# A change to a kernel

A Trainium2 kernel in raw Bass. Each change is traced through the code before it is run; then its result is given, and at the end why.

## The inputs

From the reference program:

~~~python
kernel_name = 'mk_flamingo_gated_d4_seqx_r4_0b0c73'
~~~

The reference program's inputs, by name, type and shape:

~~~text
x: float32 [2, 512, 512]
ctx_2048: float32 [2, 1024, 512]
mask_BxS2_ff1: float32 [2, 1024]
mask_BxS2_ik0: int32 [2, 1024]
g_xattn: float32 [4]
g_ffn: float32 [4]
L0_xattn_Wq: float32 [512, 512]
L0_xattn_bq: float32 [512]
L0_xattn_Wk: float32 [512, 512]
L0_xattn_bk: float32 [512]
L0_xattn_Wv: float32 [512, 512]
L0_xattn_bv: float32 [512]
L0_xattn_Wqf: float32 [64, 32]
L0_xattn_Wkf: float32 [64, 32]
L0_xattn_Wo: float32 [512, 512]
L0_xattn_bo: float32 [512]
L0_ffn_W_up: float32 [2048, 512]
L0_ffn_W_gate: float32 [2048, 512]
L0_ffn_W_down: float32 [512, 2048]
L1_xattn_Wq: float32 [512, 512]
L1_xattn_bq: float32 [512]
L1_xattn_Wk: float32 [512, 512]
L1_xattn_bk: float32 [512]
L1_xattn_Wv: float32 [512, 512]
L1_xattn_bv: float32 [512]
L1_xattn_Wo: float32 [512, 512]
L1_xattn_bo: float32 [512]
L1_xattn_ln_gamma: float32 [512]
L1_xattn_ln_beta: float32 [512]
L1_xattn_residual_scale: float32 []
L1_ffn_Wq: float32 [512, 512]
L1_ffn_keys: float32 [4, 128, 2, 64]
L1_ffn_e_down: float32 [4096, 512]
L1_ffn_e_up: float32 [4096, 512]
L2_xattn_wq: float32 [512, 512]
L2_xattn_bq: float32 [512]
L2_xattn_wkv: float32 [1024, 512]
L2_xattn_bkv: float32 [1024]
L2_xattn_wp: float32 [512, 512]
L2_xattn_bp: float32 [512]
L2_ffn_w_gate: float32 [512, 8]
L2_ffn_wi_0: float32 [8, 512, 256]
L2_ffn_wi_1: float32 [8, 512, 256]
L2_ffn_wo: float32 [8, 256, 512]
L3_xattn_Wq: float32 [512, 512]
L3_xattn_bq: float32 [512]
L3_xattn_Wk: float32 [512, 512]
L3_xattn_bk: float32 [512]
L3_xattn_Wv: float32 [512, 512]
L3_xattn_bv: float32 [512]
L3_xattn_Wo: float32 [512, 512]
L3_xattn_bo: float32 [512]
L3_ffn_gate_w: float32 [8, 512]
L3_ffn_shared_gate_w: float32 [1, 512]
L3_ffn_shared_gate_up_w: float32 [2816, 512]
L3_ffn_shared_down_w: float32 [512, 1408]
L3_ffn_w13: float32 [8, 704, 512]
L3_ffn_w2: float32 [8, 512, 352]
~~~

## The kernel

This version passes the check below. Parts that the changes do not touch are left out, as marked.

~~~python
import math
from contextlib import ExitStack, contextmanager
import concourse.bass as bass
from concourse import mybir
F32 = mybir.dt.float32
F32R = mybir.dt.float32r
U32 = mybir.dt.uint32
I32 = mybir.dt.int32
ALU = mybir.AluOpType
ACT = mybir.ActivationFunctionType
AX_X = mybir.AxisListType.X
P = 128
D = 512
DC = D // P
BATCH = 2
SEQ = 512
CTX = 1024
TOK = BATCH * SEQ
TILES = TOK // P
HALF = 512
HALVES = TOK // HALF
EPS_LN = 1e-5
EPS_TERNARY = 1e-8
NK = 128
PEER_HEADS = 4
KEY_ROWS = 32
class Env:
    def __init__(self, nc, stack, io):
        self.nc, self.stack, self.io = nc, stack, io
        self.prefix = ""
    def sem(self, name):
        return self.nc.alloc_semaphore(name=f"{self.prefix}_{name}")
def setup_block(env):
    nc, io = env.nc, env.io
    env.prefix = "setup"
# ... lines 36 to 64 left out
    env.prefix = "store"
# ... lines 66 to 71 left out
def norm_block(env, name, split=None, quantised=False, load_context=False):
    nc = env.nc
    env.prefix = f"{name}_norm"
# ... lines 75 to 77 left out
    with ExitStack() as local:
# ... lines 79 to 82 left out
        xn = local.enter_context(nc.sbuf_tensor(f"{name}_xn", [P, 4, D], F32))
        top = local.enter_context(nc.sbuf_tensor(f"{name}_norm_top", [P, 2], F32))
        tmp = local.enter_context(nc.sbuf_tensor(f"{name}_norm_tmp", [P, D], F32))
        turned = local.enter_context(nc.psum_tensor(f"{name}_turned", [P, 4, DC, P], F32))
        with nc.Block() as block:
# ... lines 88 to 95 left out
            def _(dve):
# ... lines 97 to 109 left out
                for t in range(TILES):
                    if t >= 4:
                        dve.wait_ge(transposed, t - 3)
                    row = xn[:, t % 4, :]
# ... lines 114 to 121 left out
                if split:
                    high, low = split
# ... lines 124 to 151 left out
def ternary_scales(env, name, partial, scale, half, neg_half, gate, weight):
    nc, io = env.nc, env.io
    env.prefix = f"{name}_scales"
    G, E = io["w1"].shape[0], io["w1"].shape[2] // DC
    elements = G * E * D
    parts = partial.shape[2]
    total_done, ones_made, scaled = env.sem("total_done"), env.sem("ones_made"), env.sem("scaled")
    with ExitStack() as local:
        ones = local.enter_context(nc.sbuf_tensor(f"{name}_ones", [P, P], F32))
        total = local.enter_context(nc.psum_tensor(f"{name}_total", [P, 512], F32))
# ... lines 162 to 181 left out
def ffn_block(env, name, chunks, weight, x_parts, ternary=None, peer=None, meanwhile=None):
    nc, io = env.nc, env.io
    env.prefix = name
    w1, w2, w3 = io["w1"], io.get("w2"), io["w3"]
    G, E = w1.shape[0], w1.shape[2] // DC
    NCH = len(chunks)
    starts = [sum(chunks[:c]) for c in range(NCH)]
    FULL = E // P
    STEPS = NCH * HALVES
# ... lines 191 to 194 left out
    TILE_ADDS = PEER_HEADS - 1
    ADDS = TILES * TILE_ADDS
# ... lines 197 to 199 left out
    after = [range(k * TILES // STEPS, (k + 1) * TILES // STEPS) for k in range(STEPS)]
    up_loaded, down_loaded = env.sem("up_loaded"), [env.sem(f"down_loaded{s}") for s in range(RAW)]
    hidden_psum, silu_done = env.sem("hidden_psum"), env.sem("silu_done")
    product_done = env.sem("product_done")
# ... lines 204 to 210 left out
    if peer:
        sums_done, added = env.sem("sums_done"), env.sem("added")
        kept_done, ended = env.sem("kept_done"), env.sem("ended")
    with ExitStack() as local:
        def sb(n, shape, dt=F32):
            return local.enter_context(nc.sbuf_tensor(f"{name}_{n}", shape, dt))
# ... lines 217 to 219 left out
        def load_up(sp, g):
            for side, w in enumerate((w1, w2)[:SIDES]):
                sp.dma_start(up_in[:, side, :], w[bass.ds(g, 1)].rearrange("g p n -> p (g n)")).then_inc(up_loaded, 16)
# ... lines 223 to 225 left out
            nc.scalar.copy(up_parts[0][:, s, side, :], up_in[:, side, :]).then_inc(up_high, 1)
        def low_up(pool, g, s):
            for side in range(SIDES):
# ... lines 229 to 238 stand in the diff
            down_parts = [sb(f"down_{n}", [P, 2, NCH, D], F32R) for n in ("high", "low")[:NW]]
            h_parts = [sb("h_high", [P, 2, NCH, TOK], F32R), sb("h_low", [P, 2, NCH, TOK], F32R)]
            product = sb("product", [P, PAIRS, HALF])
        else:
            down_parts, h_parts = [down_in], [sb("h", [P, 2, NCH, TOK])]
        if ternary:
            scale, half, neg_half = ternary
# ... lines 246 to 255 stand in the diff
            return [(m, n) for m in range(len(a)) for n in range(len(b)) if m + n < 2]
        with nc.Block() as block:
            @block.sync
            def _(sp):
                def load_down(g, s):
                    if FULL:
                        sp.dma_start(down_in[:, s, 0:FULL, :],
                                     w3[bass.ds(g, 1), 0:FULL * P, :].rearrange("g (c p) n -> p (g c) n", p=P)).then_inc(
# ... lines 264 to 289 left out
            def _(pe):
                up_pairs = [(i, m, n) for i in range(DC) for m, n in terms(up_parts, x_parts)]
                down_pairs = [(c, m, n) for c in range(NCH) for m, n in terms(h_parts, down_parts)]
# ... lines 293 to 304 stand in the diff
                    for side in range(SIDES):
                        for q, (i, wp, xp) in enumerate(up_pairs):
                            w = up_parts[wp][:, s, side].rearrange("p (c e) -> p c e", c=DC)
                            last = nc.tensor.matmul(hidden_ps[0:m, b, side, :], w[:, i, e0:e0 + m],
                                                    x_parts[xp][:, i, h * HALF:(h + 1) * HALF],
                                                    start=(q == 0), stop=(q == len(up_pairs) - 1))
# ... lines 311 to 317 stand in the diff
                    if t == 0:
                        pe.wait_ge(hidden_done, PAIRS + (g + 1) * STEPS)
                        if SPLIT_DOWN:
# ... lines 321 to 343 left out
            def _(act):
# ... lines 345 to 351 left out
                def silu(g, k):
                    m, b = chunks[k // HALVES], k % PAIRS
                    act.wait_ge(hidden_psum, g * STEPS + k + 1)
                    act.wait_ge(product_done, g * STEPS + k + 1)
                    nc.scalar.activation(silu_sb[0:m, b, :], hidden_ps[0:m, b, 0, :], ACT.Silu,
                                         scale=scale[0:m, 0:1] if ternary else 1.0).then_inc(silu_done, 1)
                def high_hidden(g, s, k):
                    c, h, b = k // HALVES, k % HALVES, k % PAIRS
# ... lines 360 to 382 stand in the diff
                            if k < SIDES and not last:
# ... lines 384 to 392 stand in the diff
                    group(2 * j + 2, 0)
                group(G - 1, 1, last=True)
# ... lines 395 to 416 left out
            def _(dve):
# ... lines 418 to 447 left out
                def quantise_down(g, s):
                    dve.wait_ge(down_loaded[0], DOWN_INC * (g + 1))
                    src = down_in[:, 0].rearrange("p c e -> p (c e)")
                    nc.vector.tensor_scalar(low_sign[:], src, neg_half[:, 2:3], None, ALU.is_lt).then_inc(down_high, 1)
                    dve.wait_ge(down_high, g + 1)
# ... lines 453 to 489 stand in the diff
                        if ternary:
                            if k < SIDES and not last:
# ... lines 492 to 507 stand in the diff
                group(0, 0, first=True)
                with dve.Fori(0, G // 2 - 1) as j:
# ... lines 510 to 515 left out
def expert_weights_block(env, name, G, shared, normalise, gate, weight, first):
    nc, io = env.nc, env.io
    env.prefix = f"{name}_experts"
    EX = 8
    N = EX + (1 if shared else 0)
    loaded, logits_done, step, exp_done = env.sem("loaded"), env.sem("logits_done"), env.sem("step"), env.sem("exp_done")
    with ExitStack() as local:
        def sb(n, shape, dt=F32):
            return local.enter_context(nc.sbuf_tensor(f"{name}_{n}", shape, dt))
# ... lines 525 to 527 left out
        total, inv, pick = sb("total", [P, TILES, 2]), sb("inv", [P, TILES, 2]), sb("pick", [P, 2, TILES, EX])
# ... lines 529 to 588 left out
def product_keys_block(env, name, sims, bar, extra, G, first):
    nc, io = env.nc, env.io
    env.prefix = f"{name}_keys"
# ... lines 592 to 594 left out
    kept_done, tile_done = env.sem("kept_done"), env.sem("tile_done")
    best_done, pairs_done, pairs_used = env.sem("best_done"), env.sem("pairs_done"), env.sem("pairs_used")
    with ExitStack() as local:
        def sb(n, shape, dt=F32):
            return local.enter_context(nc.sbuf_tensor(f"{name}_{n}", shape, dt))
# ... lines 600 to 606 left out
        with nc.Block() as block:
# ... lines 608 to 636 left out
            def _(act):
                def pair_sums(t):
                    act.wait_ge(best_done, t + 1)
                    if t >= 2:
                        act.wait_ge(pairs_used, t - 1)
                    for f in range(H):
                        for i in range(8):
                            last = nc.scalar.activation(pairs[:, t % 2, f, i, :], best[:, t % 2, f, 1, :], ACT.Identity,
                                                        bias=best[:, t % 2, f, 0, i:i + 1])
                    last.then_inc(pairs_done, 1)
                for n in range(H * HALVES):
                    f, h = n // HALVES, n % HALVES
                    act.wait_ge(q_psum, n + 1)
                    nc.scalar.copy(qT[:, f, h * HALF:(h + 1) * HALF], q_ps[:, n % 4, :]).then_inc(q_done, 1)
                for t in range(TILES):
# ... lines 652 to 655 left out
                    act.wait_ge(sims_done, t + 1)
                    nc.scalar.copy(sims[:, t, :, 0:KEY_ROWS], full[:, t % 2, :, 0:KEY_ROWS]).then_inc(kept_done, 1)
# ... lines 658 to 665 stand in the diff
                first["gpsimd"](pool)
            @block.vector
            def _(dve):
# ... lines 669 to 689 left out
                def best_pairs(t):
# ... lines 691 to 701 left out
                    link(nc.vector.tensor_tensor(reach[:].rearrange("p f a b -> p (f a) b"),
                                                 reach[:].rearrange("p f a b -> p (f a) b"),
                                                 past[:].rearrange("p f a -> p (f a)").unsqueeze(2).to_broadcast([P, H * 8, 8]),
                                                 ALU.mult))
                    link(nc.vector.tensor_reduce(extra[:, G - 1, t:t + 1], reach[:].rearrange("p f a b -> p (f a b)"),
                                                 AX_X, ALU.add))
                    dve.sem_inc(pairs_used, 1)
                for t in range(TILES):
# ... lines 710 to 716 stand in the diff
    HD = 32
# ... lines 718 to 741 stand in the diff
            return range(0)
        span = LAST_ROW - FIRST_ROW + 1
        return range((u - FIRST_ROW) * ROWS // span, (u - FIRST_ROW + 1) * ROWS // span)
    FIRST_ITEMS = [(0, 0), (0, 1), (0, 2), (0, 3), (0, 4), (1, 3), (1, 4), (1, 0), (1, 1), (1, 2)]
    def bank_order():
        order = list(FIRST_ITEMS)
        if less_max_rows:
# ... lines 749 to 755 stand in the diff
                if less_max_rows and u == TURN_AT and n + 1 < SETS:
                    order.append((n + 1, TURN))
        return order + [(SETS - 1, SUMS)]
    place = {item: j for j, item in enumerate(bank_order())}
# ... lines 760 to 770 stand in the diff
        def psum(n, shape):
            return local.enter_context(nc.psum_tensor(f"{name}_{n}", shape, F32))
        ctxT = env.ctxT
        values, probs = sb("values", [P, V_SLOTS, KT, P]), sb("probs", [P, P_SLOTS, HG, SEQ])
        k_stack, q_stack = sb("k_stack", [P, 2, HG, CTX], F32R), sb("q_stack", [P, 2, HG, SEQ], F32R)
        kh, kl = sb("kh", [P, CTX], F32R), sb("kl", [P, CTX], F32R)
        qh, ql = sb("qh", [P, SEQ], F32R), sb("ql", [P, SEQ], F32R)
        wk, wq, wv = (sb(n, [P, 2, DC * P]) for n in ("wk", "wq", "wv"))
        bk, bq, bv = sb("bk", [P, 2, 1]), sb("bq", [P, 2, 1]), sb("bv", [P, 2, P])
        ones, inv, total = sb("ones", [P, HD]), sb("inv", [P, SEQ]), sb("total", [P, HG, SEQ])
# ... lines 781 to 787 stand in the diff
            mh, ml = sb("mh", [HG * QT, P], F32R), sb("ml", [HG * QT, P], F32R)
        def bank(n, i):
            return product_ps[:, place[n, i] % 2, :]
        with nc.Block() as block:
            @block.sync
            def _(sp):
# ... lines 794 to 798 left out
                def stack(n):
                    s = n % 2
                    sp.wait_ge(product_free, place[n, QUERIES] + 1)
                    if n >= 2:
                        sp.wait_ge(scores_done, UNITS * (n - 1))
                    for h in range(HG):
                        for dst, parts in ((k_stack, (kh, kl, kh)), (q_stack, (qh, qh, ql))):
                            for r in range(3):
                                sp.dma_start(dst[HD * r:HD * (r + 1), s, h, :].bitcast(F32),
                                             parts[r][HD * h:HD * (h + 1), :].bitcast(F32)).then_inc(stacked[h], 16)
                def fold(n):
                    s = n % 2
                    sp.wait_ge(product_free, place[n, TURN] + 1)
                    for r, part in enumerate((mh, ml)):
# ... lines 813 to 825 stand in the diff
                        sp.wait_ge(product_free, place[2 * f - 1, QUERIES] + 1)
                        load_weights(f + 1)
                    if less_max_rows and n + 1 < SETS:
                        fold(n + 1)
                    if n + AHEAD < SETS:
                        stack(n + AHEAD)
            @block.tensor
            def _(pe):
                def chunk(n, i, c):
                    b, f = n % BATCH, n // BATCH
                    s = f % 2
                    if c == 0:
                        if place[n, i] > 1:
                            pe.wait_ge(product_free, place[n, i] - 1)
                        pe.wait_ge(w_loaded[s], LOADS * (f // 2 + 1))
                    if i <= QUERIES:
                        at = b * CTX + i * HALF
                        w, moving = (wk, ctxT[:, c, at:at + HALF]) if i in KEYS else (wq, env.xT[:, c, b * SEQ:(b + 1) * SEQ])
                        last = nc.tensor.matmul(bank(n, i), w[:, s, c * P:(c + 1) * P], moving,
                                                start=(c == 0), stop=(c == DC - 1))
                    else:
                        at = b * CTX + ((i - VALUES[0]) * (KT // 2) + c) * P
                        for d in range(DC):
                            last = nc.tensor.matmul(bank(n, i)[:, c * P:(c + 1) * P], ctxT[:, d, at:at + P],
                                                    wv[:, s, d * P:(d + 1) * P], start=(d == 0), stop=(d == DC - 1))
                    if c == DC - 1:
                        last.then_inc(product_done, 1)
                def row(n, r):
# ... lines 854 to 858 left out
                    nc.tensor.matmul(rows_ps[:, r % R_SLOTS, :], q_stack[0:FOLD, n % 2, h, q * P:(q + 1) * P],
                                     k_stack[0:FOLD, n % 2, h, i * HALF:(i + 1) * HALF], start=True, stop=True).then_inc(
                                         rows_done, 1)
                def turn(n):
                    pe.wait_ge(joined, n + 1)
                    pe.wait_ge(product_free, place[n, TURN] - 1)
                    nc.tensor.transpose(bank(n, TURN)[0:HG * QT, 0:P], less_max[:], env.ident[:]).then_inc(product_done, 1)
                def scores(n, u):
                    kt, h = u // HG, u % HG
# ... lines 868 to 873 stand in the diff
                    if v >= S_SLOTS:
                        pe.wait_ge(exp_done, v - S_SLOTS + 1)
                    nc.tensor.matmul(s_ps[:, v % S_SLOTS, :], k_stack[0:depth, n % 2, h, kt * P:(kt + 1) * P],
# ... lines 877 to 917 stand in the diff
                        scores(n, u)
                        if n + 1 < SETS:
                            for r in rows_at(u):
                                row(n + 1, r)
                        if u in CHUNK_AT and n + AHEAD < SETS:
                            chunk(n + AHEAD, *CHUNK_AT[u])
# ... lines 924 to 930 stand in the diff
                    act.wait_ge(product_done, place[n, i] + 1)
                    if i == TURN:
                        if n:
                            act.wait_ge(folded, FOLDED * n)
                        nc.scalar.copy(mh[:], bank(n, i)[0:HG * QT, 0:P]).then_inc(high_done, 1)
                        return
                    if i in (0, QUERIES) and n:
                        for h in range(HG):
                            act.wait_ge(stacked[h], STACKS * n)
                    dst = kh[:, i * HALF:(i + 1) * HALF] if i in KEYS else qh[:]
                    bias = (bk if i in KEYS else bq)[:, n // BATCH % 2, :]
                    nc.scalar.activation(dst, bank(n, i), ACT.Identity, bias=bias).then_inc(high_done, 1)
# ... lines 943 to 953 stand in the diff
                    nc.scalar.activation(probs[:, g % P_SLOTS, h, :], s_ps[:, v % S_SLOTS, :], ACT.Exp, **kinds).then_inc(
                        exp_done, 1)
                def take(n):
                    act.wait_ge(pv_done, KT * (n + 1))
                    if n:
                        act.wait_ge(norm_done, n)
                    nc.scalar.copy(heads[:], o_ps[:]).then_inc(taken, 1)
# ... lines 961 to 965 left out
                for n in range(SETS):
                    for u in range(UNITS):
                        exponential(n, u)
                        if u == COPY_AT and n:
                            take(n - 1)
                        if SPLIT_AT.get(u, TURN) <= QUERIES and n + AHEAD < SETS:
                            high(n + AHEAD, SPLIT_AT[u])
                        if less_max_rows and u == TURN_AT and n + 1 < SETS:
                            high(n + 1, TURN)
# ... lines 975 to 994 stand in the diff
                    if i == TURN:
                        dve.wait_ge(high_done, highs[n, i] + 1)
                        nc.vector.tensor_tensor(ml[:], bank(n, i)[0:HG * QT, 0:P], mh[:].bitcast(F32), ALU.subtract).then_inc(
                            product_free, 1)
                        return
                    if i in VALUES:
                        dve.wait_ge(product_done, place[n, i] + 1)
                        if n >= V_SLOTS and i == VALUES[0]:
                            dve.wait_ge(pv_done, KT * (n - V_SLOTS + 1))
                        t0 = (i - VALUES[0]) * (KT // 2)
                        nc.vector.tensor_tensor(values[:, n % V_SLOTS, t0:t0 + KT // 2, :],
                                                bank(n, i).rearrange("p (t e) -> p t e", e=P),
                                                bv[:, n // BATCH % 2, :].unsqueeze(1).to_broadcast([P, KT // 2, P]),
                                                ALU.add).then_inc(product_free, 1)
                        return
                    key = i in KEYS
                    halves = slice(i * HALF, (i + 1) * HALF) if key else slice(0, SEQ)
                    parts, to = (kh, kl) if key else (qh, ql)
                    dve.wait_ge(high_done, highs[n, i] + 1)
                    nc.vector.scalar_tensor_tensor(to[:, halves], bank(n, i), (bk if key else bq)[:, n // BATCH % 2, :],
                                                   parts[:, halves].bitcast(F32), ALU.add, ALU.subtract).then_inc(
                                                       product_free, 1)
                def maximum(n, r):
                    dve.wait_ge(rows_done, ROWS * n + r + 1)
                    nc.vector.tensor_reduce(row_max[:, r % HALVES_K, r // HALVES_K:r // HALVES_K + 1],
                                            rows_ps[:, r % R_SLOTS, :], AX_X, ALU.max, negate=True).then_inc(max_done, 1)
                def join(n):
                    dve.wait_ge(max_done, ROWS * (n + 1))
# ... lines 1023 to 1032 stand in the diff
                        dve.wait_ge(product_done, place[n, SUMS] + 1)
                        if n:
# ... lines 1035 to 1061 stand in the diff
                for n in range(SETS):
                    for u in range(UNITS):
                        if less_max_rows and u == TURN_AT and n + 1 < SETS:
                            join(n + 1)
                        if n + 1 < SETS:
                            for r in rows_at(u):
                                maximum(n + 1, r)
                        if u in SPLIT_AT and n + AHEAD < SETS:
# ... lines 1070 to 1085 stand in the diff
    turned, copied = env.sem("turned"), env.sem("copied")
    with nc.psum_tensor(f"{name}_back_ps", [P, 4, DC, P], F32) as ps, nc.Block() as block:
        @block.tensor
# ... lines 1089 to 1101 left out
def linear_attention_block(env, name, heads_out, ternary, partial, rows, scratch):
    nc, io = env.nc, env.io
    env.prefix = f"{name}_attn"
    HEADS, HD, FD = 16, 32, 64
    FG, HG = 4, 4
    VC = HD + 1
    KT, QT = CTX // P, SEQ // P
    CT = BATCH * KT
    PAIR = 2 * VC
    K_PARTS, Q_PARTS = BATCH * CTX // HALF, TOK // HALF
# ... lines 1112 to 1119 left out
    ctx_loaded, wv_loaded, w_loaded, maps_loaded = (env.ctx_loaded, env.sem("wv_loaded"), env.sem("w_loaded"),
# ... lines 1121 to 1125 left out
    o_done, norm_done, inv_step = env.sem("o_done"), env.sem("norm_done"), env.sem("inv_step")
    with ExitStack() as local:
        def sb(n, shape, dt=F32):
            return local.enter_context(nc.sbuf_tensor(f"{name}_{n}", shape, dt))
        def psum(n):
            return local.enter_context(nc.psum_tensor(f"{name}_{n}", [P, 2, HALF], F32))
# ... lines 1132 to 1138 left out
        inv = sb("inv", [P, 2, HG, 1])
# ... lines 1140 to 1142 left out
        with nc.Block() as block:
# ... lines 1144 to 1185 left out
            def _(pe):
# ... lines 1187 to 1197 left out
                with pe.Fori(0, FG) as f:
# ... lines 1199 to 1202 left out
                    for i in range(K_PARTS + Q_PARTS):
                        w, moving, n = (wk, ctxT, i) if i < K_PARTS else (wq, env.xT, i - K_PARTS)
                        to = slot(i)
# ... lines 1206 to 1209 left out
                    for m in range(GUESTS):
                        to = slot(K_PARTS + Q_PARTS + m)
# ... lines 1212 to 1326 left out
def key_mask_block(env, name, keep_mask):
    nc, io = env.nc, env.io
    env.prefix = f"{name}_mask"
    loaded, step = env.sem("loaded"), env.sem("step")
    n = BATCH * CTX // P
    with ExitStack() as local:
        raw = local.enter_context(nc.sbuf_tensor(f"{name}_mask_raw", [P, n], I32))
        keep = local.enter_context(nc.sbuf_tensor(f"{name}_keep", [P, n], F32))
# ... lines 1335 to 1346 left out
def quantise_rows(nc, link, src, dst, top, tmp):
    MAGIC = 1.5 * 2 ** 23
    s, inv = top[:, 0:1], top[:, 1:2]
# ... lines 1350 to 1355 left out
def output_block(env, name, heads_out, gate, wo_dram, quantised=False, after_norm=False, feature_major=False):
    nc, io = env.nc, env.io
    env.prefix = f"{name}_out"
# ... lines 1359 to 1361 left out
    LOADS = 16 * (5 if after_norm else 2)
    with ExitStack() as local:
        def sb(n, shape, dt=F32):
            return local.enter_context(nc.sbuf_tensor(f"{name}_{n}", shape, dt))
        wo, bo, aT = sb("wo", [P, DC, D]), sb("bo", [P, D]), sb("aT", [P, 2, DC, P])
# ... lines 1367 to 1474 left out
def build(nc, io, out, stages):
    with ExitStack() as stack:
        env = Env(nc, stack, io)
        env.x = stack.enter_context(nc.sbuf_tensor("x", [P, TILES, D], F32))
        env.ident = stack.enter_context(nc.sbuf_tensor("ident", [P, P], F32))
        env.gates = stack.enter_context(nc.sbuf_tensor("gates", [P, 8], F32))
        env.tanh_gates = stack.enter_context(nc.sbuf_tensor("tanh_gates", [P, 8], F32))
        env.iota8 = stack.enter_context(nc.sbuf_tensor("iota8", [P, 8], F32))
        env.eps_ln = stack.enter_context(nc.sbuf_tensor("eps_ln", [P, 1], F32))
# ... lines 1484 to 1508 left out
                    keep_mask = sb("keep_mask", [P, 2, BATCH * CTX // P])
# ... lines 1510 to 1562 left out
                sims, bar = sb("sims", [P, TILES, PEER_HEADS, KEY_ROWS + NK]), sb("bar", [P, TILES * PEER_HEADS])
                extra = sb("extra", [P, G, TILES])
# ... lines 1565 to 1637 left out
~~~

## The check

Each version is built for the chip and then run in the instruction-level simulator with its race detector on. The run must end, and the outputs must be finite and agree with the reference within bounds. A version can fail by a data race, a semaphore race, a deadlock, NaN or inf, wrong values, a read of memory that it has not written, or a refusal by the build. The simulator fills memory that was never written with NaN and refuses most reads of bytes that still belong to an earlier tile.

## Change 1, to the kernel above

~~~diff
--- before.py
+++ after.py
@@ -229,10 +229,54 @@
                 pool.wait_ge(up_high, SIDES * g + side + 1)
                 nc.gpsimd.tensor_tensor(up_parts[1][:, s, side, :], up_in[:, side, :],
                                         up_parts[0][:, s, side, :].bitcast(F32), ALU.subtract).then_inc(up_ready, 1)
+        if peer:
+            sims, bar, extra = peer
+            I1 = E // NK
+            sums = sb("sums", [P, PEER_HEADS, E])
+            routes = [sb("routes0", [P, TILES, E])]
+        def pair_sums(act, g, t):
+            for h in range(PEER_HEADS):
+                if not isinstance(g, int) or g or t:
+                    if h:
+                        act.wait_ge(added, (g * TILES + t - 1) * TILE_ADDS + h)
+                    else:
+                        act.wait_ge(kept_done, (g * TILES + t - 1) * PEER_HEADS + 1)
+                for a in range(I1):
+                    last = nc.scalar.activation(sums[:, h, a * NK:(a + 1) * NK], sims[:, t, h, KEY_ROWS:KEY_ROWS + NK],
+                                                ACT.Identity, bias=sims[:, t, h, bass.ds(g * I1 + a, 1)])
+                last.then_inc(sums_done, 1)
+        def routes_tile(dve, g, s, t):
+            row = routes[s][:, t, :]
+            tile = g * TILES + t
+            def keep(h):
+                n = t * PEER_HEADS + h
+                dve.wait_ge(sums_done, tile * PEER_HEADS + h + 1)
+                to = sums[:, h, :] if h else row
+                nc.vector.scalar_tensor_tensor(to, sums[:, h, :], bar[:, n:n + 1], sums[:, h, :], ALU.is_ge,
+                                               ALU.mult).then_inc(kept_done, 1)
+            def add(h):
+                dve.wait_ge(kept_done, tile * PEER_HEADS + h + 1)
+                if h > 1:
+                    dve.wait_ge(added, g * ADDS + t * TILE_ADDS + h - 1)
+                nc.vector.tensor_tensor(row, row, sums[:, h, :], ALU.add).then_inc(added, 1)
+            keep(0)
+            keep(1)
+            keep(2)
+            add(1)
+            keep(3)
+            add(2)
+            add(3)
+        def routes_end(dve, g, s, half):
+            tiles = slice(half * (TILES // HALVES), (half + 1) * (TILES // HALVES))
+            dve.wait_ge(added, ADDS * g + (half + 1) * (TILES // HALVES) * TILE_ADDS)
+            nc.vector.tensor_tensor(routes[s][:, tiles, E - 1], routes[s][:, tiles, E - 1],
+                                    extra[:, bass.ds(g, 1), tiles].rearrange("p g t -> p (g t)"), ALU.add).then_inc(ended, 1)
         if meanwhile:
             meanwhile({"sync": lambda sp: load_up(sp, 0),
                        "scalar": lambda act: [high_up(act, 0, 0, side) for side in range(SIDES)],
-                       "gpsimd": lambda pool: low_up(pool, 0, 0)})
+                       "gpsimd": lambda pool: low_up(pool, 0, 0),
+                       "scalar_tile": lambda act, t: pair_sums(act, 0, t),
+                       "vector_tile": lambda dve, t: routes_tile(dve, 0, 0, t)})
             env.prefix = name
         down_in = sb("down_in", [P, RAW, NCH, D])
         if SPLIT_DOWN:
@@ -246,10 +290,7 @@
             low_sign = sb("low_sign", [P, DC * E])
         silu_sb = sb("silu", [P, PAIRS, HALF])
         if peer:
-            sims, bar, extra = peer
-            I1 = E // NK
-            routes = sb("routes", [P, 2, TILES, E])
-            sums = sb("sums", [P, PEER_HEADS, E])
+            routes.append(sb("routes1", [P, TILES, E]))
         hidden_ps = local.enter_context(nc.psum_tensor(f"{name}_hidden", [P, PAIRS, 2, HALF], F32))
         y_ps = local.enter_context(nc.psum_tensor(f"{name}_y", [P, YB, D], F32))
         def terms(a, b):
@@ -293,12 +334,8 @@
                 def up_step(g, s, k):
                     if k == 0:
                         pe.wait_ge(up_ready, UP_READY * (g + 1))
-                        if peer and not isinstance(g, int):
-                            pe.wait_ge(added, ADDS * (g + 1))
-                            pe.wait_ge(ended, g + 1)
-                    if peer and isinstance(g, int) and k < HALVES:
-                        pe.wait_ge(added, ADDS * g + TILE_ADDS * (TILES // HALVES) * (k + 1))
-                        pe.wait_ge(ended, g + 1)
+                    if peer and k < HALVES:
+                        pe.wait_ge(ended, HALVES * g + k + 1)
                     c, h, b = k // HALVES, k % HALVES, k % PAIRS
                     m, e0 = chunks[c], starts[c]
                     pe.wait_ge(product_done, g * STEPS + k + 1)
@@ -311,7 +348,7 @@
                     if peer:
                         for t in range(HALF // P):
                             last = nc.tensor.transpose(hidden_ps[:, b, 1, t * P:(t + 1) * P],
-                                                       routes[:, s, h * (HALF // P) + t, c * P:(c + 1) * P],
+                                                       routes[s][:, h * (HALF // P) + t, c * P:(c + 1) * P],
                                                        env.ident[:])
                     last.then_inc(hidden_psum, 1)
                 def down_tile(g, s, t, loads):
@@ -360,23 +397,12 @@
                     m = chunks[c]
                     act.wait_ge(product_done, PAIRS + g * STEPS + k + 1)
                     nc.scalar.copy(h_parts[0][0:m, s, c, h * HALF:(h + 1) * HALF], product[0:m, b, :]).then_inc(high_done, 1)
-                def pair_sums(g, t):
-                    for h in range(PEER_HEADS):
-                        if not isinstance(g, int) or g or t:
-                            if h:
-                                act.wait_ge(added, (g * TILES + t - 1) * TILE_ADDS + h)
-                            else:
-                                act.wait_ge(kept_done, (g * TILES + t - 1) * PEER_HEADS + 1)
-                        for a in range(I1):
-                            last = nc.scalar.activation(sums[:, h, a * NK:(a + 1) * NK], sims[:, t, h, KEY_ROWS:KEY_ROWS + NK],
-                                                        ACT.Identity, bias=sims[:, t, h, bass.ds(g * I1 + a, 1)])
-                        last.then_inc(sums_done, 1)
                 def group(g, s, last=False):
                     for k in range(STEPS + 1):
                         if k < STEPS:
                             silu(g, k)
                             if peer and not last:
-                                pair_sums(g + 1, k)
+                                pair_sums(act, g + 1, k)
                         if SPLIT_DOWN and k:
                             high_hidden(g, s, k - 1)
                         if not ternary:
@@ -384,9 +410,6 @@
                                 high_up(act, g + 1, 1 - s, k)
                             if SPLIT_DOWN and 1 <= k <= NCH:
                                 high_down(g, s, k - 1)
-                if peer:
-                    for t in range(TILES):
-                        pair_sums(0, t)
                 group(0, 0)
                 with act.Fori(0, G // 2 - 1) as j:
                     group(2 * j + 1, 1)
@@ -453,37 +476,13 @@
                     nc.vector.scalar_tensor_tensor(down_parts[0][:, s].rearrange("p c e -> p (c e)"), src, half[:, 2:3],
                                                    low_sign[:], ALU.is_gt, ALU.subtract).then_inc(down_ready, 1)
                     dve.wait_ge(down_ready, g + 1)
-                def routes_tile(g, s, t):
-                    row = routes[:, s, t, :]
-                    tile = g * TILES + t
-                    def keep(h):
-                        n = t * PEER_HEADS + h
-                        dve.wait_ge(sums_done, tile * PEER_HEADS + h + 1)
-                        to = sums[:, h, :] if h else row
-                        nc.vector.scalar_tensor_tensor(to, sums[:, h, :], bar[:, n:n + 1], sums[:, h, :], ALU.is_ge,
-                                                       ALU.mult).then_inc(kept_done, 1)
-                    def add(h):
-                        dve.wait_ge(kept_done, tile * PEER_HEADS + h + 1)
-                        if h > 1:
-                            dve.wait_ge(added, g * ADDS + t * TILE_ADDS + h - 1)
-                        nc.vector.tensor_tensor(row, row, sums[:, h, :], ALU.add).then_inc(added, 1)
-                    keep(0)
-                    keep(1)
-                    keep(2)
-                    add(1)
-                    keep(3)
-                    add(2)
-                    add(3)
-                def routes_end(g, s):
-                    dve.wait_ge(added, ADDS * (g + 1))
-                    nc.vector.tensor_tensor(routes[:, s, :, E - 1], routes[:, s, :, E - 1],
-                                            extra[:, bass.ds(g, 1), :].rearrange("p g t -> p (g t)"), ALU.add).then_inc(
-                                                ended, 1)
                 def group(g, s, first=False, last=False):
                     for k in range(STEPS + SPLIT_DOWN):
                         hidden_step(g, s, k)
                         if peer and not last:
-                            routes_tile(g + 1, 1 - s, k)
+                            routes_tile(dve, g + 1, 1 - s, k)
+                            if k % (STEPS // HALVES) == STEPS // HALVES - 1:
+                                routes_end(dve, g + 1, 1 - s, k // (STEPS // HALVES))
                         if k < STEPS and not first:
                             for t in after[k]:
                                 output(g - 1, t)
@@ -492,16 +491,13 @@
                                 quantise_up(g + 1, 1 - s, k)
                             if k == SIDES:
                                 quantise_down(g, s)
-                    if peer and not last:
-                        routes_end(g + 1, 1 - s)
                 dve.sem_inc(product_done, PAIRS)
                 if SPLIT_DOWN:
                     dve.sem_inc(hidden_done, PAIRS)
                 dve.sem_inc(y_used, TILES)
                 if peer:
-                    dve.sem_inc(ended, 1)
-                    for t in range(TILES):
-                        routes_tile(0, 0, t)
+                    for part in range(HALVES):
+                        routes_end(dve, 0, 0, part)
                 if ternary:
                     for side in range(SIDES):
                         quantise_up(0, 0, side)
@@ -658,8 +654,13 @@
                     nc.scalar.copy(sims[:, t, :, KEY_ROWS:], full[:, t % 2, :, NK:2 * NK]).then_inc(kept_done, 1)
                     if t:
                         pair_sums(t - 1)
+                    if t >= 2:
+                        first["scalar_tile"](act, t - 2)
+                    if t == 2:
+                        first["scalar"](act)
                 pair_sums(TILES - 1)
-                first["scalar"](act)
+                for t in range(TILES - 2, TILES):
+                    first["scalar_tile"](act, t)
                 act.wait_ge(kept_done, 2 * TILES)
             @block.gpsimd
             def _(pool):
@@ -710,7 +711,11 @@
                     best_keys(t)
                     if t:
                         best_pairs(t - 1)
+                    if t >= 2:
+                        first["vector_tile"](dve, t - 2)
                 best_pairs(TILES - 1)
+                for t in range(TILES - 2, TILES):
+                    first["vector_tile"](dve, t)
 def streamed_attention_block(env, name, aT, keep_mask=None):
     nc, io = env.nc, env.io
     env.prefix = f"{name}_attn"
@@ -718,24 +723,26 @@
     FG, HG = 4, 4
     KT, QT, HALVES_K = CTX // P, SEQ // P, CTX // HALF
     SCALE = HD ** -0.5
-    BOUND = math.exp(50.0)
+    BOUND = 50.0
     SETS = FG * BATCH
     UNITS = HG * KT
     ROWS = HG * QT * HALVES_K
     KEYS, QUERIES, VALUES = (0, 1), 2, (3, 4)
     TURN, SUMS = 5, 6
-    S_SLOTS, R_SLOTS, P_SLOTS, V_SLOTS = 3, 2, 3, 3
+    less_max_rows = keep_mask is None
+    S_SLOTS, R_SLOTS, P_SLOTS, V_SLOTS = 3 if less_max_rows else 5, 2, 3, 3
+    SUMMED = range(SETS - 1 if less_max_rows else SETS - 2, SETS)
+    EARLY = 5
     FOLD, FOLDS = 3 * HD, 2
     AHEAD = 2
-    less_max_rows = keep_mask is None
-    SUMS_AT, TURN_AT, COPY_AT = 10, 28, 3
+    SUMS_AT, TURN_AT, COPY_AT = 7, 28, 3
     FIRST_ROW, LAST_ROW, PV_AT = 5, 26, 2
-    CHUNK_AT = {u: (item, c) for item, units in (((3), (0, 1, 3, 4)), ((4), (5, 7, 8, 9)), ((0), (11, 12, 13, 15)),
-                                                 ((1), (16, 17, 19, 20)), ((2), (21, 23, 24, 25)))
+    CHUNK_AT = {u: (item, c) for item, units in ((3, (0, 1, 3, 4)), (4, (8, 9, 10, 12)), (0, (13, 14, 15, 16)),
+                                                 (1, (17, 18, 20, 21)), (2, (22, 23, 24, 26)))
                 for c, u in enumerate(units)}
     SPLIT_AT = {max(u for u in CHUNK_AT if CHUNK_AT[u][0] == i) + 1: i for i in range(5)}
     INVERT_AT = {SUMS_AT + 1 + part: part for part in range(4)}
-    NORM_AT = SUMS_AT + 6
+    NORM_KT = (SUMS_AT + 6) // HG
     STACKS, FOLDED, LOADS = 16 * 6, 16 * FOLDS, 16 * 6
     def rows_at(u):
         if not less_max_rows or not FIRST_ROW <= u <= LAST_ROW:
@@ -749,7 +756,7 @@
             order.append((0, TURN))
         for n in range(SETS):
             for u in range(UNITS):
-                if u == SUMS_AT and n:
+                if u == (PV_AT if n - 1 in SUMMED else SUMS_AT) and n:
                     order.append((n - 1, SUMS))
                 if u in CHUNK_AT and CHUNK_AT[u][1] == 0 and n + AHEAD < SETS:
                     order.append((n + AHEAD, CHUNK_AT[u][0]))
@@ -760,11 +767,11 @@
     highs = {item: j for j, item in enumerate(it for it in bank_order() if it[1] not in (*VALUES, SUMS))}
     w_loaded = [env.sem(f"w_loaded{s}") for s in range(2)]
     stacked = [env.sem(f"stacked{h}") for h in range(HG)]
-    folded, ones_made = env.sem("folded"), env.sem("ones_made")
+    folded, ones_made, stack_ones, summed = env.sem("folded"), env.sem("ones_made"), env.sem("stack_ones"), env.sem("summed")
     product_done, product_free, high_done = env.sem("product_done"), env.sem("product_free"), env.sem("high_done")
     scores_done, exp_done, clipped, pv_done = env.sem("scores_done"), env.sem("exp_done"), env.sem("clipped"), env.sem("pv_done")
     rows_done, max_done, joined = env.sem("rows_done"), env.sem("max_done"), env.sem("joined")
-    norm_done, added, taken = env.sem("norm_done"), env.sem("added"), env.sem("taken")
+    norm_done, added, taken, inverted = env.sem("norm_done"), env.sem("added"), env.sem("taken"), env.sem("inverted")
     with ExitStack() as local:
         def sb(n, shape, dt=F32):
             return local.enter_context(nc.sbuf_tensor(f"{name}_{n}", shape, dt))
@@ -781,7 +788,7 @@
         heads = sb("heads_raw", [P, SEQ])
         s_ps, o_ps = psum("s_ps", [P, S_SLOTS, SEQ]), psum("o_ps", [P, SEQ])
         product_ps = psum("product_ps", [P, 2, HALF])
-        depth = P if less_max_rows else FOLD
+        depth = FOLD + FOLDS if less_max_rows else FOLD
         if less_max_rows:
             rows_ps = psum("rows_ps", [P, R_SLOTS, HALF])
             row_max, less_max = sb("row_max", [P, HALVES_K, HG * QT]), sb("less_max", [P, HG * QT])
@@ -813,13 +820,11 @@
                         sp.dma_start(q_stack[FOLD + r:FOLD + r + 1, s].rearrange("p h q -> p (h q)").bitcast(F32),
                                      part[:].bitcast(F32)).then_inc(folded, 16)
                 load_weights(0)
+                stack(0)
                 load_weights(1)
                 if less_max_rows:
-                    sp.wait_ge(ones_made, 3)
-                stack(0)
+                    fold(0)
                 stack(1)
-                if less_max_rows:
-                    fold(0)
                 for n in range(SETS):
                     if n + AHEAD < SETS and (n + AHEAD) % BATCH == 0 and (n + AHEAD) // BATCH + 1 < FG:
                         f = (n + AHEAD) // BATCH
@@ -868,6 +873,7 @@
                     if kt == 0:
                         if less_max_rows and h == 0:
                             pe.wait_ge(folded, FOLDED * (n + 1))
+                            pe.wait_ge(stack_ones, 1)
                         if not less_max_rows:
                             pe.wait_ge(stacked[h], STACKS * (n + 1))
                     v = UNITS * n + u
@@ -877,41 +883,47 @@
                                      q_stack[0:depth, n % 2, h, :], start=True, stop=True).then_inc(scores_done, 1)
                 def pv(g):
                     n, kt = g // KT, g % KT
-                    if less_max_rows:
-                        pe.wait_ge(exp_done, HG * (g + 1))
-                    else:
-                        pe.wait_ge(clipped, g + 1)
+                    pe.wait_ge(exp_done, HG * (g + 1))
                     if kt == 0:
                         pe.wait_ge(product_free, max(place[n, i] for i in VALUES) + 1)
                         if n:
                             pe.wait_ge(taken, n)
+                        if n in SUMMED:
+                            pe.wait_ge(product_free, place[n, SUMS] - 1)
                     for h in range(HG):
                         last = nc.tensor.matmul(o_ps[HD * h:HD * (h + 1), :], values[:, n % V_SLOTS, kt, HD * h:HD * (h + 1)],
                                                 probs[:, g % P_SLOTS, h, :], start=(kt == 0), stop=(kt == KT - 1))
                     last.then_inc(pv_done, 1)
+                    if n in SUMMED:
+                        for h in range(HG):
+                            last = nc.tensor.matmul(bank(n, SUMS)[HD * h:HD * (h + 1), :], ones[:], probs[:, g % P_SLOTS, h, :],
+                                                    start=(kt == 0), stop=(kt == KT - 1))
+                        last.then_inc(summed, 1)
+                        if kt == KT - 1:
+                            pe.wait_ge(summed, (n - SUMMED[0] + 1) * KT)
+                            pe.sem_inc(product_done, 1)
                 def sums(n):
                     pe.wait_ge(added, (KT - 1) * (n + 1))
+                    pe.wait_ge(ones_made, 1)
                     pe.wait_ge(product_free, place[n, SUMS] - 1)
                     for h in range(HG):
                         last = nc.tensor.matmul(bank(n, SUMS)[HD * h:HD * (h + 1), :], ones[:], total[:, h, :],
                                                 start=True, stop=True)
                     last.then_inc(product_done, 1)
                 pe.wait_ge(env.ctx_loaded, 16 * BATCH)
-                pe.wait_ge(ones_made, 3 if less_max_rows else 1)
-                early = len(FIRST_ITEMS) - 3
-                for n, i in FIRST_ITEMS[:early]:
+                for n, i in FIRST_ITEMS[:EARLY]:
                     for c in range(DC):
                         chunk(n, i, c)
-                for j in range(3 * DC):
-                    chunk(*FIRST_ITEMS[early + j // DC], j % DC)
+                for j in range(EARLY * DC):
+                    chunk(*FIRST_ITEMS[EARLY + j // DC], j % DC)
                     if less_max_rows:
-                        for r in range(j * ROWS // (3 * DC), (j + 1) * ROWS // (3 * DC)):
+                        for r in range(j * ROWS // (EARLY * DC), (j + 1) * ROWS // (EARLY * DC)):
                             row(0, r)
                 if less_max_rows:
                     turn(0)
                 for n in range(SETS):
                     for u in range(UNITS):
-                        if u == SUMS_AT and n:
+                        if u == SUMS_AT and n and n - 1 not in SUMMED:
                             sums(n - 1)
                         if less_max_rows and u == TURN_AT and n + 1 < SETS:
                             turn(n + 1)
@@ -924,7 +936,6 @@
                         if u % HG == PV_AT and KT * n + u // HG:
                             pv(KT * n + u // HG - 1)
                 pv(KT * SETS - 1)
-                sums(SETS - 1)
             @block.scalar
             def _(act):
                 def high(n, i):
@@ -943,11 +954,17 @@
                 def exponential(n, u):
                     kt, h = u // HG, u % HG
                     v, g = UNITS * n + u, KT * n + kt
-                    act.wait_ge(scores_done, v + 1)
+                    if less_max_rows:
+                        act.wait_ge(scores_done, v + 1)
+                    else:
+                        act.wait_ge(clipped, v + 1)
                     if h == 0 and g >= P_SLOTS:
                         before = g - P_SLOTS
                         act.wait_ge(pv_done, before + 1)
-                        act.wait_ge(added, before // KT * (KT - 1) + max(before % KT, 1))
+                        if before // KT in SUMMED:
+                            act.wait_ge(summed, before - KT * SUMMED[0] + 1)
+                        else:
+                            act.wait_ge(added, before // KT * (KT - 1) + max(before % KT, 1))
                     tile = n % BATCH * KT + kt
                     kinds = dict(scale=SCALE) if less_max_rows else dict(bias=keep_mask[:, 1, tile:tile + 1],
                                                                          scale=keep_mask[:, 0, tile:tile + 1])
@@ -975,20 +992,28 @@
                 take(SETS - 1)
             @block.gpsimd
             def _(pool):
-                for g in range(KT * SETS):
-                    n, kt = g // KT, g % KT
-                    if kt == 0:
-                        continue
-                    if less_max_rows:
-                        pool.wait_ge(exp_done, HG * (g + 1))
-                    else:
-                        pool.wait_ge(clipped, g + 1)
-                    if kt == 1 and n:
-                        pool.wait_ge(product_done, place[n - 1, SUMS] + 1)
-                    if kt > 1:
-                        pool.wait_ge(added, (KT - 1) * n + kt - 1)
-                    first = probs[:, (g - 1) % P_SLOTS] if kt == 1 else total[:]
-                    nc.gpsimd.tensor_tensor(total[:], first, probs[:, g % P_SLOTS], ALU.add).then_inc(added, 1)
+                def normalise(n):
+                    b, f = n % BATCH, n // BATCH
+                    pool.wait_ge(inverted, n + 1)
+                    pool.wait_ge(taken, n + 1)
+                    nc.gpsimd.tensor_tensor(aT[:, f, b * SEQ:(b + 1) * SEQ], heads[:], inv[:], ALU.mult).then_inc(norm_done, 1)
+                if less_max_rows:
+                    nc.gpsimd.memset(k_stack[FOLD:FOLD + FOLDS].bitcast(F32), 1.0).then_inc(stack_ones, 1)
+                for n in range(SETS):
+                    for kt in range(KT):
+                        g = KT * n + kt
+                        if kt and n not in SUMMED:
+                            pool.wait_ge(exp_done, HG * (g + 1))
+                            if kt == 1 and n:
+                                pool.wait_ge(product_done, place[n - 1, SUMS] + 1)
+                            if kt > 1:
+                                pool.wait_ge(added, (KT - 1) * n + kt - 1)
+                            first = probs[:, (g - 1) % P_SLOTS] if kt == 1 else total[:]
+                            nc.gpsimd.tensor_tensor(total[:], first, probs[:, g % P_SLOTS], ALU.add).then_inc(added, 1)
+                        if kt == NORM_KT and n:
+                            normalise(n - 1)
+                normalise(SETS - 1)
+                pool.wait_ge(norm_done, SETS)
             @block.vector
             def _(dve):
                 def low(n, i):
@@ -1023,10 +1048,10 @@
                     if n:
                         dve.wait_ge(product_done, place[n - 1, TURN] + 1)
                     nc.vector.tensor_tensor(less_max[:], row_max[:, 0, :], row_max[:, 1, :], ALU.min).then_inc(joined, 1)
-                def clip(g):
-                    dve.wait_ge(exp_done, HG * (g + 1))
-                    row = probs[:, g % P_SLOTS].rearrange("p h q -> p (h q)")
-                    nc.vector.tensor_scalar(row, row, BOUND, 1.0 / BOUND, ALU.min, ALU.max).then_inc(clipped, 1)
+                def clip(v):
+                    dve.wait_ge(scores_done, v + 1)
+                    scores = s_ps[:, v % S_SLOTS, :]
+                    nc.vector.tensor_scalar(scores, scores, BOUND / SCALE, -BOUND / SCALE, ALU.min, ALU.max).then_inc(clipped, 1)
                 def invert(n, part):
                     cols = slice(part * P, (part + 1) * P)
                     if part == 0:
@@ -1035,27 +1060,18 @@
                             dve.wait_ge(norm_done, n)
                     last = nc.vector.reciprocal(inv[:, cols], bank(n, SUMS)[:, cols])
                     if part == SEQ // P - 1:
-                        last.then_inc(product_free, 1)
-                def normalise(n):
-                    b, f = n % BATCH, n // BATCH
-                    dve.wait_ge(product_free, place[n, SUMS] + 1)
-                    dve.wait_ge(taken, n + 1)
-                    nc.vector.tensor_tensor(aT[:, f, b * SEQ:(b + 1) * SEQ], heads[:], inv[:], ALU.mult).then_inc(norm_done, 1)
+                        last.then_inc(inverted, 1)
+                        dve.wait_ge(inverted, n + 1)
+                        dve.sem_inc(product_free, 1)
                 nc.vector.memset(ones[:], 1.0).then_inc(ones_made, 1)
-                if less_max_rows:
-                    nc.vector.memset(k_stack[FOLD:P].bitcast(F32), 1.0).then_inc(ones_made, 1)
-                    nc.vector.memset(q_stack[FOLD:P].bitcast(F32), 0.0).then_inc(ones_made, 1)
-                dve.wait_ge(w_loaded[0], LOADS)
-                dve.wait_ge(w_loaded[1], LOADS)
-                early = len(FIRST_ITEMS) - 3
-                for n, i in FIRST_ITEMS[:early]:
+                for n, i in FIRST_ITEMS[:EARLY]:
                     low(n, i)
-                for j in range(3 * DC):
+                for j in range(EARLY * DC):
                     if less_max_rows:
-                        for r in range(j * ROWS // (3 * DC), (j + 1) * ROWS // (3 * DC)):
+                        for r in range(j * ROWS // (EARLY * DC), (j + 1) * ROWS // (EARLY * DC)):
                             maximum(0, r)
                     if j % DC == DC - 1:
-                        low(*FIRST_ITEMS[early + j // DC])
+                        low(*FIRST_ITEMS[EARLY + j // DC])
                 if less_max_rows:
                     join(0)
                     low(0, TURN)
@@ -1070,16 +1086,12 @@
                             low(n + AHEAD, SPLIT_AT[u])
                         if u in INVERT_AT and n:
                             invert(n - 1, INVERT_AT[u])
-                        if u == NORM_AT and n:
-                            normalise(n - 1)
                         if less_max_rows and u == TURN_AT and n + 1 < SETS:
                             low(n + 1, TURN)
-                        if not less_max_rows and u % HG == HG - 1:
-                            clip(KT * n + u // HG)
+                        if not less_max_rows:
+                            clip(UNITS * n + u)
                 for part in range(SEQ // P):
                     invert(SETS - 1, part)
-                normalise(SETS - 1)
-                dve.wait_ge(norm_done, SETS)
 def token_major_block(env, name, aT, heads_out):
     nc = env.nc
     env.prefix = f"{name}_back"
~~~

### Trace

1. Hunks in order.
- FFN head: `sims, bar, extra`, `sums` and `routes0` now precede `meanwhile`. `pair_sums`, `routes_tile` and `routes_end` take their engine as an argument. Two lambdas are added.
- FFN body: `routes1` is appended later. PE waits on `ended` per half. Transposes read `routes[s]`. The ACT and DVE prologues shrink, and `routes_end` runs twice per group.
- Keys block: ACT and DVE run `scalar_tile`/`vector_tile` for t-2, with tiles 6 and 7 at the end. `first["scalar"]` runs at t == 2.
- Streamed attention constants: `BOUND`, `S_SLOTS` 3 or 5, `SUMMED`, `EARLY`, `SUMS_AT` 7, new `CHUNK_AT`, `NORM_KT`. The bank order and semaphores change, and `depth` becomes 98.
- Streamed attention engines: SP start order, PE `pv` with in-place sums, ACT waits, GpSimd `normalise` and memset, DVE clip in PSUM. The `q_stack` memset and the DVE `w_loaded` waits are removed.

2. FFN shape. `pair_sums(act, g + 1, k)` for k < STEPS must cover 8 tiles, so STEPS = 8 and NCH = 4; with 128-wide chunks E = 512 and I1 = 4. `routes0` takes 16 KiB and `sums` 8 KiB per partition, now live beside the keys block. That block's buffer sizes are largely left out, so no total can be formed.

3. Can the interleaving lock? At iteration t ACT issues keys `pair_sums(t-1)`, then FFN tile t-2, which waits for `kept_done` and `added` of FFN tile t-3. DVE makes those in its iteration t-1, after `best_keys(t-1)` and `best_pairs(t-2)`. Their ACT inputs were issued in ACT iteration t-1. At t=2, tile 0 has no wait. At t=5, tile 3 needs `added >= 6+h`, and DVE did tile 2 in iteration 4. The tail has keys 7, then tiles 6 and 7 on both engines. No cycle.

4. Does ACT read `sims` before its own copy has landed? The keys `kept_done >= 16` wait now stands after the tiles, and the VectorE page's warning about same-engine reads (a stale ScalarE `scale` operand included) applies. For tile t-2, from t = 3 on: keys `pair_sums(t-1)` waits `pairs_used >= t-2`, so DVE finished `best_pairs(t-3)`. That needed `pairs_done >= t-2`, carried by the last activation of `pair_sums(t-3)`, issued after the copies of tile t-2 on a strict FIFO engine. Tile 6: `pair_sums(7)` waits `pairs_used >= 6`, reaching `pair_sums(5)`, issued after tile 6's copies. Tile 7: FFN `kept_done >= 25` follows DVE `keep(0)` of tile 6, which waited `sums_done >= 25` from ACT, issued after tile 7's copies. A chain exists for each, though it leans on in-order completion.

5. `bar` for tile t-2 is a DVE product of `best_pairs(t-2)`, one iteration earlier. Visible writes there go through `link`; the exact lines for `bar` are left out. `first["scalar"]` at t == 2 needs the `up_in` load; the sync body is left out.

6. Route halves. `added` reaches 12 after tiles 0–3 and 24 after 8. `routes_end(g, s, half)` waits `24g + 12(half+1)`. PE step k=0 uses h=0, tiles 0–3, and waits `ended >= 2g+1`; k=1 waits `2g+2`. DVE calls occur at k=3 (half 0) and k=7 (half 1). For g=0 the `for part in range(HALVES)` loop gives 1 and 2. Counts agree. Slot 1-s is rewritten only after `hidden_step(g, s, 0)`, after all transposes of g-1. `routes1` is first written in `group`, after the keys block's end.

7. Attention start. Items (0,0),(0,1),(0,2) raise `product_free` to 3, freeing `stack(0)`. PE then runs item 5's chunk 0 (wait 4) and `row(0,0)`. The 32 rows spread over 20 steps on both sides identically. At j=8 PE needs `product_free >= 6`; DVE gives it at j=3 after maxima whose rows PE has issued. `fold(0)` waits 11 = place[0,TURN]+1, then `stack(1)` needs 10. High (1,0) needs `stacked` 96, already met by `stack(0)`. No lock.

8. Who orders the DVE bias reads, with `w_loaded` waits gone? PE waits `LOADS * (f // 2 + 1)` = 96, all six loads, before `product_done`. ACT or DVE waits follow that, so `bk`, `bq`, `bv` are covered.

9. Depth 98: rows 96–97 of `k_stack` come from the GpSimd memset, awaited by `pe.wait_ge(stack_ones, 1)`. Rows 96–97 of `q_stack` come from `fold`, awaited by `folded`. Rows 98–127 are no longer read; `row` reads only 0:96. The memset starts at partition 96 in SBUF and does not touch stack rows.

10. Bank order in the middle. Item 3 is at u=0, SUMS at 7, item 4 at 8, item 0 at 13. DVE frees at 5, 11 (last invert), 13. Item 0 needs SUMS freed, done at u=11. TURN at 28 needs item 1, freed at 22. The free order equals place order.

11. Last sets with mask: `SUMMED` = {6,7}. Let place[5,SUMS]=X; then (6,SUMS)=X+1 and (7,SUMS)=X+2. `pv(48)` at n=6, u=6 waits `product_free >= X`, freeing bank X+1's former item (7,QUERIES). `sums(5)` at u=7 uses the other bank and raises `product_done` first. `pv(55)` at n=7, u=2 completes set 6 by `summed >= 8`, then increments. `pv(56)` at u=6 waits X+1, meaning (5,SUMS) was inverted. Without mask only set 7: its bank was (7,TURN)'s, freed in n=6. Each accumulation starts per quadrant and keeps its own bank. `ones_made` was awaited in earlier `sums`.

12. Probability slots: reuse for a summed set waits `pv_done` and `summed >= before - 8*SUMMED[0] + 1`; others wait `added`. GpSimd's `added` counts to 7 per unsummed set, matching `sums`.

13. Clip: `s_ps` uses 5 banks, plus `o_ps` 1 and `product_ps` 2, exactly 8; without mask 3+2+1+2 = 8. DVE reads and writes PSUM fp32 with one tensor input, legal. ACT waits `clipped, v + 1`; PE reuse waits `exp_done`. Clamping raw scores to ±50/SCALE equals clamping the exponent for kept keys. For masked keys the result depends on the `keep_mask` lines left out; a bias giving about zero is harmless beside kept keys.

14. Normalising: GpSimd operands are SBUF only. `inverted` and `taken` guard `inv` and `heads`; `invert(n,0)` waits `norm_done, n`, and `take(n)` too. At kt=3 GpSimd waits for inverts at u=8–11, which for a set outside `SUMMED` need `sums(n-1)` at u=7 and hence only adds of the previous set. `product_free` rises after `dve.wait_ge(inverted, n + 1)`. The final `pool.wait_ge(norm_done, SETS)` closes the block.

15. Forecast: no fault found. The riskiest access is ACT's read of `sims` tile 7 before keys `kept_done` is awaited, closed through `act.wait_ge(kept_done, (g * TILES + t - 1) * PEER_HEADS + 1)` and FIFO completion. Left over are SBUF space in the keys block and the unseen mask bias. A pass is expected.

Verdict before the run: it passes the check (chance of passing: 79 in 100).

### Result

The version deadlocked.

~~~text
DeadlockException: Deadlock detected!
simulate(): machine quiescent with 20 timeline(s) still parked — deadlock:
  core 0 I-2972: parked on SemWait { wait: SyncWait { sync_type: semaphore, id: 130, ant_name: Some("L1_attn_attn_product_free"), wait_mode: sem_ge_imm, wait_value: Some(15), wait_reg: None }, receive_overhead_ns: 0 }
  core 0 I-3356: parked on SemWait { wait: SyncWait { sync_type: semaphore, id: 133, ant_name: Some("L1_attn_attn_exp_done"), wait_mode: sem_ge_imm, wait_value: Some(18), wait_reg: None }, receive_overhead_ns: 29 }
  core 0 I-4614: parked on SemWait { wait: SyncWait { sync_type: semaphore, id: 134, ant_name: Some("L1_attn_attn_clipped"), wait_mode: sem_ge_imm, wait_value: Some(18), wait_reg: None }, receive_overhead_ns: 8 }
  core 0 I-5327: parked on SemWait { wait: SyncWait { sync_type: semaphore, id: 133, ant_name: Some("L1_attn_attn_exp_done"), wait_mode: sem_ge_imm, wait_value: Some(20), wait_reg: None }, receive_overhead_ns: 8 }
  core 0 I-5530: parked on SemWait { wait: SyncWait { sync_type: semaphore, id: 131, ant_name: Some("L1_attn_attn_high_done"), wait_mode: sem_ge_imm, wait_value: Some(7), wait_reg: None }, receive_overhead_ns: 7 }
[cut]
~~~

## Trying a fix

The message, whose list is cut, closes a circle between VectorE and ScalarE at unit 17 of set 0. `SPLIT_AT` maps 16 + 1 to item 0. There VectorE runs `low(2, 0)` before `clip(17)`; `highs[2, 0]` is 6, so it waits for `high_done` 7. ScalarE runs `exponential(0, 17)` before `high(2, 0)`, so it waits for `clipped` 18, which `clip(17)` would supply. Downstream, `scores(0, 22)` on TensorE waits for `exp_done` 18, GpSimd's add for g = 4 waits for 20, and SP's `stack(2)` waits for `product_free` 15. The change set it off: a clip now precedes each exponential, yet `clip(UNITS * n + u)` kept its place at the end of the unit. Units 22 and 27 carry the same slip. VectorE can clip before `low`; moving the one call cures all three and leaves ScalarE's order alone.

~~~diff
--- before.py
+++ after.py
@@ -1083,4 +1083,6 @@
                             for r in rows_at(u):
                                 maximum(n + 1, r)
+                        if not less_max_rows:
+                            clip(UNITS * n + u)
                         if u in SPLIT_AT and n + AHEAD < SETS:
                             low(n + AHEAD, SPLIT_AT[u])
@@ -1089,6 +1091,4 @@
                         if less_max_rows and u == TURN_AT and n + 1 < SETS:
                             low(n + 1, TURN)
-                        if not less_max_rows:
-                            clip(UNITS * n + u)
                 for part in range(SEQ // P):
                     invert(SETS - 1, part)
~~~

The clip of unit u now needs only `scores(n, u)`, which TensorE issues before that unit's chunk and `pv`. ScalarE can then pass its exponential and reach `high`, which releases `low`. Semaphore totals, buffers and the order of `product_free` stay as they were. The inverts of sets outside `SUMMED` still follow `sums` at unit 7. What remains is a fault hidden behind this one: the summed last sets, the left-out mask bias, or the keys block. A pass is likelier than not. Chance of passing: 82 in 100.

The patched version passed the check.

The run confirms the cause and the move of `clip(UNITS * n + u)`: the check passes, though the patched version was not run on a chip. The patch cures the fault and keeps the change whole. It gives up letting a unit's `low` or `invert` start before that unit's clip. By the code, ScalarE's `high` ahead of `exponential` would be another place to mend; no run tried that.

## Why change 1 failed

The deciding rule comes from the code: each engine's block meets its waits in program order, so where two handoffs of one unit run in opposite directions, at least one of the two engines must give its own before it waits for the other's. Here VectorE waited in `low` before its clip, and ScalarE waited in `exponential` before its `high`. Units 5 and 13 passed because values items return before `high_done`.

Before the change, `clip(g)` waited for `exp_done`, and no exponential waited for the clip of its own unit, so its late position was safe. A chip would very likely hang too (not run), since the Trainium skill's page on debugging hangs lists unsatisfiable semaphore waits as a cause.

The trace in hindsight. No step ran the main loop of ACT against that of DVE in the masked case. Step 13 noted "ACT waits `clipped, v + 1`" and closed on banks, operand legality and slot reuse. It left open whether DVE reaches `clip(v)` without ACT's later work of the same unit. Step 10 checked only the order in which banks are freed, and step 7 tested for a lock only in the prologue.

The printed lines gave the cycle. Writing out one unit of `SPLIT_AT` with a key item, on both engines and in the order of their calls, shows it. The old clip followed ACT's exponentials. ACT's exponential then waited for `scores_done` and, at a probability slot's reuse, for work on the key tile `P_SLOTS` back. The change reversed that handoff, which called for a fresh look at the call's place. Step 15's "no fault found" was therefore false.

To carry over. When a change reverses which of two engines waits for the other in a loop step, write both engines' order of calls for one step that also holds their other handoff. Two handoffs in opposite directions lock when each engine waits for the other's before it gives its own; one engine that gives first is enough to prevent that.
